# A change to a kernel

A Trainium2 kernel in raw Bass. Each change is traced through the code before it is run; then its result is given, and at the end why.

## The inputs

From the reference program:

~~~python
kernel_name = 'mk_adaln_d1_jaxref_r4_a2eb44'
~~~

The reference program's inputs, by name, type and shape:

~~~text
L0_attn_x: float32 [8, 1024, 256]
L0_attn_wq: float32 [256, 256]
L0_attn_aq: float32 [16, 256]
L0_attn_bq: float32 [256, 16]
L0_attn_wk: float32 [256, 256]
L0_attn_ak: float32 [16, 256]
L0_attn_bk: float32 [256, 16]
L0_attn_wv: float32 [256, 256]
L0_attn_av: float32 [16, 256]
L0_attn_bv: float32 [256, 16]
L0_attn_wo: float32 [256, 256]
L0_attn_ao: float32 [16, 256]
L0_attn_bo: float32 [256, 16]
L0_ffn_Wg: float32 [4, 256]
L0_ffn_bg: float32 [4]
L0_ffn_Wi: float32 [1024, 256]
L0_ffn_Wo: float32 [256, 1024]
L0_ffn_A: float32 [4, 4, 256]
L0_ffn_B: float32 [4, 1024, 4]
L0_c: float32 [8, 256]
L0_wmod: float32 [256, 1536]
~~~

## The kernel

This version passes the check below. Parts that the changes do not touch are left out, as marked.

~~~python
from contextlib import ExitStack
# ... lines 2 to 7 stand in the diff
ACT = mybir.ActivationFunctionType
AX = mybir.AxisListType
P = 128
DH = 16
HG = 4
# ... lines 13 to 15 left out
KS = SPLIT * DH
# ... lines 17 to 27 left out
UNITS = attention_units()
NU = len(UNITS)
GROUPS = 4
MAX_BANKS = 3
# ... lines 32 to 53 left out
def pe_cost(step):
    if step[0] == "mx":
# ... lines 56 to 62 stand in the diff
    steps = max_steps()
    if 0 < k < LATE_MAXIMA or first_batch and g == 0 and k < LATE_MAXIMA:
# ... lines 65 to 71 left out
def opened(name, *a):
    steps = [(name, *a)]
    while steps[-1][0] in GOES_ON:
        steps.append((GOES_ON[steps[-1][0]], *a))
    return steps + [("vs", *a)] * (name == "va")
# ... lines 77 to 96 stand in the diff
        spare = [opened(*p) for p in pj[len(PJ_UNITS):]] * pre
        dense = ffn
# ... lines 99 to 105 stand in the diff
                slots[u] += opened(*p)
            for i, u in enumerate(V_UNITS):
                slots[u] += opened("va", i)
        else:
            for i in range(STAT_PARTS):
# ... lines 111 to 135 stand in the diff
        c, kt = UNITS[k]
        mx = unit_maxima(u, pre and not post, lead)
        following = []
        if u + 1 < GROUPS * NU or lead:
            following = score_steps((u + 1) // NU % 2, *UNITS[(u + 1) % NU])
        if k in HALF_READ and (pre or g < 2):
# ... lines 142 to 147 stand in the diff
            held = [together.pop()]
        begun = len([s for s in together if s[0] in ("fb", "fa")])
# ... lines 150 to 153 left out
        beside = chains[u]
# ... lines 155 to 161 left out
            if s[0] == "mx" and s[2:] == max_steps()[-1]:
# ... lines 163 to 168 left out
    at = {s: i for i, s in enumerate(plan)}
    if pre:
# ... lines 171 to 189 stand in the diff
def chain_steps(names):
    parts = {"ls": STAT_PARTS, "ln": NORM_PARTS, "ro": ROUTE_PARTS}
    return [(n, i) for n in names for i in range(parts[n[:2]])]
# ... lines 193 to 214 stand in the diff
            plan += [(name, half, ft + i) for i in range(2) for name in ("fa", "fx")]
            plan += [("fb", half, ft + i) for i in range(2)]
        plan += [s for t in range(4) for s in opened("wa", half, t)]
# ... lines 218 to 223 stand in the diff
        names.append(f"bank{bank}")
    if step[0] in DENSE and step[0] not in GOES_ON or step[0] in CLOSES:
# ... lines 226 to 254 left out
        bank = None
# ... lines 256 to 259 left out
        elif s in open_at:
# ... lines 261 to 269 left out
def walk(eng, batches, run, late=None, passes=(), until=None):
    counts = {}
    bank_next = [0]
    def phase(plan, it):
        steps, bank_next[0] = with_banks(plan, bank_next[0])
        held_back = []
        for s, bank in steps:
            def done(name, now=dict(counts)):
                return now.get(name, 0)
# ... lines 279 to 286 left out
            for n in tallied(s, bank):
# ... lines 288 to 294 stand in the diff
    phase(body_plan(pre=True, post=False, lead=True, ahead=True), 0)
    for it in range(1, batches - 1):
        phase(body_plan(pre=True, post=True, lead=True, ahead=it + 2 < batches), it)
    phase(body_plan(pre=False, post=True, lead=False, ahead=False), batches - 1)
    phase(epilogue_plan(), batches)
# ... lines 300 to 305 stand in the diff
    F = Wi.shape[0]
    E, RK, _ = A.shape
    T = S // P
    KC = D // P
    FT = F // P
    HB = S // 2
# ... lines 312 to 315 left out
    out_t = out.rearrange("b (t p) d -> b t p d", p=P)
# ... lines 317 to 329 stand in the diff
        bg_b = sb("bg_b", [P, E])
        prio = sb("prio", [P, T, E])
        mod_t = sb("mod_t", [P, NB, 8])
# ... lines 333 to 352 stand in the diff
        ratio_b = sb("ratio_b", [P, 2, HB])
        low_st = sb("low_st", [P, 2, S], BF16)
# ... lines 355 to 364 left out
        nt = sb("nt", [P, 4, T])
# ... lines 366 to 371 left out
        x2n = hid[:, :, :].rearrange("p a b -> p (a b)")[:, 0:T * D].rearrange("p (t d) -> p t d", t=T)
        hid_f = hid[:, :, :].rearrange("p a b -> p (a b)")
        wi_raw = hid_f[:, 0:FT * D].rearrange("p (t d) -> p t d", t=FT)
        wo_raw = hid_f[:, FT * D:2 * FT * D].rearrange("p (t f) -> p t f", t=KC)
# ... lines 376 to 398 stand in the diff
        dense = ctx.enter_context(nc.psum_tensor("dense", [P, 2, HB], F32))
# ... lines 400 to 410 left out
        v_d = nc.dram_tensor("values_scratch", [2, S, D], F32, kind="Internal").ap()
# ... lines 412 to 421 left out
        gates_out = sem("gates_out")
# ... lines 423 to 427 left out
        norm1_ready = sem("norm1_ready")
        norm2_ready = sem("norm2_ready")
        norm_chain = sem("norm_chain")
        dense_full = sem("dense_full")
# ... lines 432 to 437 stand in the diff
        part3_ready = sem("part3_ready")
        rows_chain = sem("rows_chain")
        ROW_LINKS = 2 * ROW_QUERIES + 2
        blank_out = sem("blank_out")
        stack_in = [[sem(f"stack_in{s}{half}") for half in range(2)] for s in range(2)]
        parts_out = [sem(f"parts_out{i}") for i in range(2)]
# ... lines 444 to 453 left out
        v_out = [sem(f"v_out{i}") for i in range(2)]
        vg_in = [sem(f"vg_in{i}") for i in range(2)]
        pv_done = sem("pv_done")
        ov_free = sem("ov_free")
# ... lines 458 to 467 left out
        WNAMES = "qkvo"
        NORM_LINKS = 2 * T + 1 + 2 + 3 * 3 + 1
# ... lines 470 to 473 left out
        def _(sp):
# ... lines 475 to 493 left out
            def run(step, done, it, bank):
                kind, *a = step
                db, db_b = dense_bank(bank)
                if kind == "xin":
                    after(sp, dense_full, done("full"))
                    sp.dma_start(xin[:, :, :], x_t[(done("xin") + 1) % NB]).then_inc(xin_in, 16)
                elif kind == "xl":
# ... lines 501 to 509 stand in the diff
                elif kind == "ps":
                    ot, later = a
                    sp.wait_ge(part3_ready, done("pj") - later)
                    for s in range(2):
# ... lines 514 to 520 stand in the diff
                    after(sp, scores_ready, done("qk"))
                    sp.wait_ge(parts_out[ot], done(f"ps{ot}") * (2 * 16))
                    rows = slice(lower * HG * DH, (lower + 1) * HG * DH)
                    cols = slice(half * HB, (half + 1) * HB)
                    sp.wait_ge(blank_out, 16)
# ... lines 526 to 533 left out
                elif kind == "vs":
                    i = a[0]
# ... lines 536 to 542 stand in the diff
                    for i in range(2):
                        sp.wait_ge(v_out[i], 16 * done(f"vs{i}"))
                    sp.wait_ge(consts_ready, 7)
                    rows = v_d[done("vg") // GROUPS % 2].rearrange("(t p) d -> p t d", p=P)
                    for j in range(HG):
                        head = slice((HG * g + j) * DH, (HG * g + j + 1) * DH)
                        sp.dma_start(v_g[:, g % 2, :, j, 0:DH], rows[:, :, head]).then_inc(vg_in[g % 2], 16)
# ... lines 550 to 561 left out
        def _(pool):
# ... lines 563 to 601 left out
            def run(step, done, it, bank):
                kind, *a = step
                if kind == "qk":
                    slot, ch, kt, h0, heads = a
                    if kt // 4 == ch and h0 + heads == HG:
                        par = UNITS.index((ch, kt)) % 2
                        pool.wait_ge(exp_done, done("qk") + 1)
                        after(pool, fenced, done("qk diagonal"))
                        nc.gpsimd.tensor_tensor(fence[:, 0:1], fence[:, 1:2], fence[:, 2:3],
                                                ALU.mult).then_inc(fenced, 1)
                        tri = probs[:, par, :, 0:P]
                        nc.gpsimd.affine_select(
                            out=tri, in_=tri, compare_op=ALU.is_ge, fill=0.0, base=0,
# ... lines 615 to 625 stand in the diff
                    nc.gpsimd.tensor_tensor(hid[:, ft, :], hid[:, ft, :], second[:, ft % 2, :],
                                            ALU.add).then_inc(hid_ready, 1)
                elif kind == "op":
                    i = a[0]
                    half = i // 2
                    pool.wait_ge(x1_in[half], 16 * done(f"xl{half}"))
                    pool.wait_ge(dense_free[bank], done(f"bank{bank}"))
# ... lines 633 to 642 left out
        def _(pe):
            def setup(i, db, db_b):
# ... lines 645 to 692 left out
                elif i == 17:
                    pe.wait_ge(expert_in, 16 * (1 + E))
                    for k in range(KC):
                        last = nc.tensor.transpose(db[:, k * 32:(k + 1) * 32], r_raw[0:32, k * P:(k + 1) * P],
                                                   ident[0:32, 0:32])
                elif i == 18:
                    pe.wait_ge(setup_chain, 17)
                    for t in range(FT):
# ... lines 701 to 719 stand in the diff
                return last
            def run(step, done, it, bank):
                kind, *a = step
                db, db_b = dense_bank(bank)
# ... lines 724 to 756 left out
                elif kind == "pv":
# ... lines 758 to 760 left out
                    if kt == 0:
                        after(pe, ov_free, done("ov"))
                        pe.wait_ge(vg_in[slot], HG * 16 * done(f"vg{slot}"))
                    pe.wait_ge(exp_done, done("scored") + len(score_steps(slot, ch, kt)))
                    if kt // 4 == ch:
                        pe.wait_ge(masked, done("pv diagonal") + 1)
                    for j in range(HG):
                        last = nc.tensor.matmul(ov[32 * j:32 * j + 32, HB - n:HB], v_g[:, slot, kt, j, :],
                                                probs[:, par, j, 0:n],
# ... lines 770 to 778 stand in the diff
                    nc.tensor.matmul(db[:, :], b_stack[0:KS, ft * P:(ft + 1) * P],
                                     low_st[0:KS, 0, half * HB:(half + 1) * HB], start=False,
                                     stop=True).then_inc(base_full, 1)
                elif kind == "fb":
                    half, ft = a
                    pe.wait_ge(relu_done, done("fb") + 1)
# ... lines 785 to 787 left out
                elif kind == "w":
                    half, t = a
                    for ft in range(FT // 2, FT):
                        if t == 0 and ft in (FT // 2, FT - 2):
                            pe.wait_ge(hid_ready, done("fb") - (2 if ft < FT - 2 else 0))
                        last = nc.tensor.matmul(db[:, 0:D], hid[:, ft, t * P:(t + 1) * P], wo_t[:, ft, :],
                                                start=False, stop=(ft == FT - 1))
                    last.then_inc(dense_full, 1)
                elif kind in DENSE:
                    if needs_all(step):
                        evacuated(pe, done)
                    else:
                        after(pe, dense_free[bank], done(f"bank{bank}"))
# ... lines 801 to 811 stand in the diff
                        k, half = divmod(a[0], 2)
# ... lines 813 to 819 stand in the diff
                    elif kind == "mt":
                        pe.wait_ge(route_ready, done("routed"))
                        for t in range(T):
                            last = nc.tensor.transpose(db_b[0:KS, t * P:(t + 1) * P],
                                                       low_w[:, a[0], t].rearrange("p s n -> p (s n)"), ident_b[:, :])
                    elif kind == "nm":
                        pe.wait_ge(negm_split, done("ms"))
                        for t in range(T):
# ... lines 828 to 837 stand in the diff
                            for j in range(4):
                                last = nc.tensor.matmul(db[32 * j:32 * j + 32, 0:D], rout_t[:, k, :],
                                                        c_t[:, k, j * D:(j + 1) * D],
                                                        start=(k == 0), stop=(k == KC - 1))
                    elif kind == "rx":
                        for s in range(2):
# ... lines 844 to 849 stand in the diff
                        half, t = a
                        for ft in range(FT // 2):
                            if (t, ft) == (0, 0):
                                pe.wait_ge(hid_ready, done("fb") - FT // 2)
# ... lines 854 to 859 left out
        def _(act):
            def setup(i, db, db_b, done):
                if i == 0:
                    act.wait_ge(cond_in, 16)
                    nc.scalar.activation(c_sig[0:NB, :], c_raw[0:NB, :], ACT.Exp, scale=-1.0).then_inc(cond_exp, 1)
                act.wait_ge(dense_full, done("full") + 1)
                if i == 0:
                    return nc.scalar.copy(cond_t, db[:, 0:KC * NB].rearrange("p (k b) -> p k b", k=KC))
                if i == 1:
                    return nc.scalar.copy(mod_t[:, :, :].rearrange("p b n -> p n b"),
                                          db[:, 0:8 * NB].rearrange("p (n b) -> p n b", b=NB))
                if i == 2:
                    return nc.scalar.copy(gate_raw[0:NB, :], db[0:NB, :])
                if i <= 4:
# ... lines 874 to 880 stand in the diff
                if i <= 16:
                    return nc.scalar.copy(wo_t[:, 2 * (i - 13):2 * (i - 13) + 2, :],
                                          db[:, :].rearrange("p (k d) -> p k d", k=2))
                if i == 17:
                    return nc.scalar.copy(rout_t[:, :, :], db[:, 0:KC * 32].rearrange("p (k n) -> p k n", k=KC))
                if i == 18:
                    return nc.scalar.copy(b_stack[0:KS, :], db_b[0:KS, :])
            def run(step, done, it, bank):
                kind, *a = step
                db, db_b = dense_bank(bank)
                if kind == "qk":
# ... lines 892 to 896 left out
                    act.wait_ge(scores_ready, done("qk") + 1)
                    nc.scalar.activation(probs[:, par, h0:h0 + heads, 0:n],
                                         st[:, score_bank(ch, kt, h0), 0:heads * n].rearrange("p (j q) -> p j q", q=n),
                                         ACT.Exp, scale=SCORE_SCALE).then_inc(exp_done, 1)
# ... lines 901 to 907 stand in the diff
                        act.wait_ge(route_diff, done("routed") + 1)
                        nc.scalar.activation(rv[:, 1], rv[:, 0], ACT.Exp).then_inc(route_exp, 1)
                    return
                if kind == "su":
                    if a[0] == 1:
                        act.wait_ge(rows_chain, ROW_LINKS)
                        for i, stack in enumerate((q_st, k_st)):
# ... lines 915 to 921 stand in the diff
                    return
                if kind not in ("t1", "t2", "pj", "vp", "ct", "rt", "mt", "rb", "fx", "nm"):
# ... lines 924 to 949 stand in the diff
                    nc.scalar.copy(c_t[:, k, half * HB:(half + 1) * HB], db[:, :]).then_inc(dense_free[bank], 1)
                elif kind == "rt":
                    nc.scalar.copy(rout_sb[:, :], db[:, 0:D]).then_inc(dense_free[bank], 1)
                elif kind == "mt":
                    nc.scalar.copy(low_st[0:KS, a[0], :], db_b[0:KS, :]).then_inc(dense_free[bank], 1)
                elif kind == "rb":
                    nc.scalar.copy(ratio_b[:, a[0], :], db[:, :]).then_inc(dense_free[bank], 1)
# ... lines 957 to 960 left out
        def _(dve):
# ... lines 962 to 1030 left out
            def route(n, i):
# ... lines 1032 to 1079 left out
                else:
# ... lines 1081 to 1089 left out
                    nc.vector.tensor_tensor(stack[:, :, 5, :], left, stack[:, :, 2, :],
                                            ALU.subtract).then_inc(route_ready, 1)
                assert k[0] == (5, 9, 14, 15, 18, ROUTE_LINKS)[i], k[0]
            def run(step, done, it, bank):
# ... lines 1094 to 1099 stand in the diff
                        setup_gates()
                        dve.wait_ge(consts_ready, 7)
                    elif a[0] == N_PROJECTION_SETUP:
                        setup_expert()
                elif kind == "ls1":
                    if a[0] == 0:
                        dve.wait_ge(xin_in, 16 * (done("ls1 all") + 1))
                    norm_stats(xin, a[0])
                elif kind in ("ln1", "ln2"):
                    if a[0] == 0:
# ... lines 1110 to 1113 left out
                        else:
# ... lines 1115 to 1126 stand in the diff
                elif kind == "ro":
                    if a[0] == 0:
# ... lines 1129 to 1142 left out
                elif kind == "ms":
                    dve.wait_ge(max_free, done("mx"))
                    nc.vector.tensor_tensor(negm[:, 4:T, :], negm[:, 4:T, :], negm_left[:, :, :],
                                            ALU.min).then_inc(negm_ready, 1)
                    dve.wait_ge(negm_ready, done("ms") + 1)
                    nc.vector.tensor_copy(m_w[:, :, :, 0], negm[:, :, :]).then_inc(negm_hi, 1)
                    dve.wait_ge(negm_hi, done("ms") + 1)
                    nc.vector.tensor_tensor(m_w[:, :, :, 1], negm[:, :, :], m_w[:, :, :, 0],
# ... lines 1151 to 1157 stand in the diff
                    nc.vector.tensor_tensor(rest[:, par, :], db[:, :], dst[:, 0, :],
                                            ALU.subtract).then_inc(dense_free[bank], 1)
                    dve.wait_ge(dense_free[bank], done(f"bank{bank}"))
                    nc.vector.tensor_copy(dst[:, 1, :], rest[:, par, :]).then_inc(part2_ready, 1)
                elif kind == "ce":
                    g, ch = a
# ... lines 1164 to 1211 left out
def kernel(**inputs):
# ... lines 1213 to 1217 left out
    for name in _INS:
        a = np.ascontiguousarray(inputs[name])
        arrays[f"in_{name}"] = a
        args.append(nc.dram_tensor(f"in_{name}", a.shape, mybir.dt.from_np(a.dtype), kind="ExternalInput").ap())
    x = inputs["L0_attn_x"]
    args.append(nc.dram_tensor("out_x", x.shape, F32, kind="ExternalOutput").ap())
# ... lines 1224 to 1226 left out
~~~

## The check

Each version is built for the chip and then run in the instruction-level simulator with its race detector on. The run must end, and the outputs must be finite and agree with the reference within bounds. A version can fail by a data race, a semaphore race, a deadlock, NaN or inf, wrong values, a read of memory that it has not written, or a refusal by the build. The simulator fills memory that was never written with NaN and refuses most reads of bytes that still belong to an earlier tile. The race detector takes semaphore waits and drains, with what follows from them, as order. Queue order serves between TensorE's matmuls and transposes, except in the row-tile case below; on another engine it does not order a compute instruction's write after an earlier compute instruction's read, whatever the distance. It also counts as data races, when nothing orders them, two engines on one PSUM bank and 32-partition quadrant, reads included; two matmuls from different row tiles of one tiling mode into one bank and quadrant; and two Pool instructions in which different Q7 cores both read or both write the same 16 partitions, the cores being counted from each operand's start partition. A wait on an engine's compute instruction covers its earlier compute instructions. Most reads of SBUF or PSUM bytes last written under another tensor's name are refused, padding included.

## Change 1, to the kernel above

~~~diff
--- before.py
+++ after.py
@@ -2,6 +2,7 @@
 import concourse.bass as bass
 from concourse import mybir
 F32 = mybir.dt.float32
+F32R = mybir.dt.float32r
 BF16 = mybir.dt.bfloat16
 I32 = mybir.dt.int32
 ALU = mybir.AluOpType
@@ -56,7 +57,7 @@
         _, _, _, heads, qt, chunk = step
         return max_keys(qt, chunk) * heads / 2.4
     return {"ct": 520, "oa": 875, "op": 875, "t1": 520, "t2": 520, "rt": 1000, "rx": 200, "mt": 500, "rb": 300,
-            "pa": 875, "pj": 875, "va": 875, "vp": 875, "fa": 875, "fx": 1095, "fb": 220, "wa": 875, "w": 875,
+            "pa": 640, "pj": 640, "va": 680, "vp": 680, "fa": 640, "fx": 860, "fb": 220, "wa": 875, "w": 875,
             "ce": 500, "nm": 600}.get(step[0], 0)
 def unit_maxima(u, first_batch, lead):
     g, k = divmod(u, NU)
@@ -77,20 +78,30 @@
 def body_plan(pre, post, lead, ahead):
     slots = {u: [] for u in range(GROUPS * NU)}
     chains = {u: [] for u in range(GROUPS * NU)}
+    begins = {u: [] for u in range(GROUPS * NU)}
     pj = [("pa", w, ot, half) for ot in range(2) for half in range(2) for w in "qk"]
     extra = {}
     if post:
         slots[1] += [("ct", i) for i in range(4)]
         for i in range(4):
             slots[2 + i] += opened("oa", i)
-            chains[4 + i].append(("ls2", i))
-        for i, u in enumerate((7, 8, 8, 8, 9, 9, 9)):
+            chains[5 + i].append(("ls2", i))
+        for i, u in enumerate((9, 9, 9, 10, 10, 11, 11)):
             chains[u].append(("ln2", i))
-        slots[10] += [("t2", i) for i in range(4)]
-        slots[11] += [("rt",), ("rx",)]
-        for i, u in enumerate((12, 12, 13, 13, 14, 14)):
+        slots[12] += [("t2", i) for i in range(4)]
+        if pre:
+            for half in range(2):
+                chains[half].append(("hs", half))
+            for i in range(4):
+                begins[3 + i].append(("hl", i))
+        for i in range(4):
+            begins[14 + i].append(("ch", i))
+            begins[16 + i].append(("cs", i))
+        slots[13] += [("rt",), ("rx",)]
+        for i, u in enumerate((14, 15, 16, 17, 18, 19)):
             chains[u].append(("ro", i))
-        slots[16] += [("mt", v) for v in range(2)] + [("rb", half) for half in range(2)]
+        for i, p in enumerate((("mt", 0), ("mt", 1), ("rb", 0), ("rb", 1))):
+            slots[21 + i * pre].append(p)
         ffn = []
         for half in range(2):
             ffn += [opened("fa", half, ft) for ft in range(8)] + [opened("wa", half, t) for t in range(4)]
@@ -99,7 +110,7 @@
         for at, q in zip(PJ_SLOTS, spare):
             dense = dense[:at] + [q] + dense[at:]
         for i, q in enumerate(dense):
-            slots[17 + 30 * i // len(dense)] += q
+            slots[21 + 26 * i // len(dense)] += q
     if pre:
         if post:
             for u, p in zip(PJ_UNITS, pj):
@@ -111,25 +122,27 @@
                 chains[i // 2].append(("ls1", i))
             for i in range(NORM_PARTS):
                 chains[2 + i // 4].append(("ln1", i))
-            slots[4] += [("t1", i) for i in range(4)] + [("xin",)]
+            slots[4] += [("t1", i) for i in range(4)]
+            chains[5] += [("hs", half) for half in range(2)]
+            for i in range(4):
+                begins[6 + i].append(("hl", i))
             for i, p in enumerate(pj):
-                slots[5 + 2 * i] += opened(*p)
+                slots[8 + 2 * i if i < 4 else 23 + i] += opened(*p)
             for i in range(4):
-                slots[6 + 2 * i] += opened("va", i)
+                slots[10 + i] += opened("va", i)
         extra[PS_UNITS[0]] = ("ps", 0, 0)
         extra[PS_UNITS[1]] = ("ps", 1, 0)
-    if ahead and post:
-        extra[3] = ("xin",)
     if ahead:
+        extra[31] = ("xin",)
         for i in range(STAT_PARTS):
-            chains[39 + i // 2].append(("ls1", i))
+            chains[35 + i].append(("ls1", i))
         for i in range(NORM_PARTS):
-            chains[41 + i // 2].append(("ln1", i))
+            chains[42 + i // 2].append(("ln1", i))
         slots[46] += [("t1", i) for i in range(4)]
     plan = []
     if post:
         plan.append(("xl", 1))
-    extra[34] = ("xl", 0)
+    extra[37] = ("xl", 0)
     held = []
     for u in range(GROUPS * NU):
         g, k = divmod(u, NU)
@@ -142,6 +155,7 @@
             plan.append(("rs", g % 2, HALF_READ.index(k), (g + 2) % GROUPS))
         if u in extra:
             plan.append(extra[u])
+        plan += begins[u]
         together = held + slots[u]
         held = []
         if together and together[-1][0] == "fb" and u + 1 < GROUPS * NU:
@@ -171,19 +185,23 @@
         assert at["vp", 3] < at["vg", 0]
         assert at["rs", 1, 1, GROUPS - 1] < at["ps", 1, 0] < at["rs", 1, 0, 1]
         assert at["pj", "k", 0, 1] < at["ps", 0, 0] < at["rs", 0, 0, 0] and at["pj", "k", 1, 1] < at["ps", 1, 0]
+        assert at["ps", 0, 0] < at["pa", "q", 1, 0]
+    if post:
+        assert at["rb", 1] < at["fa", 0, 0] and at["w", 0, 3] < at["xl", 0]
     if ahead:
         assert at["vp", 3] < at["t1", 0] and at["ln1", NORM_PARTS - 1] < at["t1", 0]
+        assert at["vp", 3] < at["xin",] and at["pj", "k", 1, 1] < at["xin",]
     if post:
         assert at["op", 3] < at["ls2", 3] and at["ln2", NORM_PARTS - 1] < at["t2", 0]
         assert at["rx",] < at["ro", 0] and at["ro", ROUTE_PARTS - 1] < at["mt", 0]
     return plan
-POOL_IDLE = frozenset("mx pv qk nm ce ov vg ms rs t1 t2 ls1 ls2 ln1 ln2 ro ct rt rx".split())
+POOL_IDLE = frozenset("mx pv qk nm ce ov vg ms rs t1 t2 ls1 ls2 ln1 ro ct rt rx hs".split())
 LATE_MAXIMA = 9
 SHORT_STEPS = 10
-PJ_UNITS = (0, 6, 10, 11, 15)
-PJ_SLOTS = (5, 9, 13)
-V_UNITS = (7, 8, 12, 13)
-PS_UNITS = (17, 36)
+PJ_UNITS = ()
+PJ_SLOTS = (0, 1, 2, 3, 9, 10, 11, 12)
+V_UNITS = (10, 15, 19, 20)
+PS_UNITS = (25, 38)
 STAT_PARTS = 4
 NORM_PARTS = 7
 ROUTE_PARTS = 6
@@ -193,22 +211,23 @@
 def prologue_plan():
     pj = [[s for half in range(2) for w in "qk" for s in opened("pa", w, ot, half)] for ot in range(2)]
     plan = [("su", i) for i in range(N_PROJECTION_SETUP)]
-    plan += chain_steps(("ls1", "ln1")) + [("t1", i) for i in range(4)] + [("xin",)]
+    plan += chain_steps(("ls1", "ln1")) + [("t1", i) for i in range(4)]
+    plan += [s for half in range(2) for s in (("hs", half), ("hl", 2 * half), ("hl", 2 * half + 1))] + [("xin",)]
     values = [opened("va", i) for i in range(4)]
     plan += values[0] + values[1] + pj[0] + [("ps", 0, 0)]
     plan += values[2] + values[3] + [("rs", g, half, g) for g in range(2) for half in range(2)] + [("vg", 0)]
-    plan += pj[1][:6] + [("su", N_PROJECTION_SETUP)]
-    beside = [pj[1][6:]] + [[("su", i)] for i in range(N_PROJECTION_SETUP + 1, N_SETUP)]
+    plan += [("su", i) for i in range(N_PROJECTION_SETUP, N_SETUP)]
     mx = [("mx", 0, *s) for s in max_steps()]
-    for i, s in enumerate(beside):
-        plan += s + mx[4 * i:4 * i + 4]
-    assert 4 * len(beside) >= len(mx)
+    tiles = len(pj[1]) // 2
+    for i in range(tiles):
+        plan += mx[len(mx) * i // tiles:len(mx) * (i + 1) // tiles] + pj[1][2 * i:2 * i + 2]
     plan += [("ms",), ("ps", 1, 0), ("nm", 0)] + score_steps(0, *UNITS[0])
     return plan
 def epilogue_plan():
     plan = [("xl", 1), ("ce", GROUPS - 1, 1)] + [("ct", i) for i in range(4)]
     plan += [s for i in range(4) for s in opened("oa", i)]
-    plan += chain_steps(("ls2", "ln2")) + [("t2", i) for i in range(4)] + [("rt",), ("rx",)] + chain_steps(("ro",))
+    plan += chain_steps(("ls2", "ln2")) + [("t2", i) for i in range(4)] + [("rt",), ("rx",)]
+    plan += [("ch", i) for i in range(4)] + [("cs", i) for i in range(4)] + chain_steps(("ro",))
     plan += [("mt", v) for v in range(2)] + [("rb", half) for half in range(2)]
     for half in range(2):
         for ft in range(0, 8, 2):
@@ -218,6 +237,7 @@
     return plan
 N_PROJECTION_SETUP = 9
 N_SETUP = 19
+SPLIT_SETUP = (5, 6, 7, 9, 10, 11, 12)
 def tallied(step, bank):
     names = [step[0]]
     if step[0] in DENSE:
@@ -288,7 +308,9 @@
                 counts[n] = counts.get(n, 0) + 1
             if s[0] in ("mt", "rb"):
                 counts["turned"] = counts["full"]
-            if s[0] in ("vp", "rx"):
+            if s[0] == "rt":
+                counts["rt full"] = counts["full"]
+            if s[0] in ("vp", "rx", "t1", "t2"):
                 counts[f"{s[0]} bank{bank}"] = counts[f"bank{bank}"]
         assert not held_back
     phase(prologue_plan(), -1)
@@ -300,6 +322,8 @@
 def after(eng, sem, value):
     if value > 0:
         eng.wait_ge(sem, value)
+def of_half(count, half):
+    return (count - 1) // 4 * 4 + 2 * half + 2
 def adaln_block(nc, x, wq, aq, bq, wk, ak, bk, wv, av, bv, wo, ao, bo, Wg, bg, Wi, Wo, A, Bm, c, wmod, out):
     NB, S, D = x.shape
     R = aq.shape[0]
@@ -317,13 +341,20 @@
     with ExitStack() as ctx:
         def sb(name, shape, dt=F32):
             return ctx.enter_context(nc.sbuf_tensor(name, shape, dt))
+        def shared(name, shape, rounded, rounded_shape):
+            with nc.sbuf_tensor(name, shape, F32) as whole:
+                at = whole
+            return at, sb(rounded, rounded_shape, F32R)
         def sem(name):
             return ctx.enter_context(nc.semaphore(name))
         ident = sb("ident", [P, P])
         ident_b = sb("ident_b", [P, P], BF16)
         causal_rows = sb("causal_rows", [P, 2, P], BF16)
-        w_t = sb("w_t", [P, 4, KC, D])
-        wi_t = sb("wi_t", [P, KC, F])
+        w_hi = sb("w_hi", [P, 3, KC, D], F32R)
+        w_out = sb("w_out", [P, KC, D])
+        w_lo = sb("w_lo", [P, 3, KC, D], F32R)
+        wi_t = sb("wi_t", [P, KC, F], F32R)
+        wi_lo = sb("wi_lo", [P, KC, F], F32R)
         wo_t = sb("wo_t", [P, FT, D])
         rout_t = sb("rout_t", [P, KC, 32])
         b_stack = sb("b_stack", [P, F], BF16)
@@ -333,20 +364,20 @@
         mod1 = sb("mod1", [P, 4])
         mod2 = sb("mod2", [P, 4])
         gates_b = sb("gates_b", [P, 2 * D])
-        xin = sb("xin", [P, T, D])
+        xin, xin_r = shared("xin", [P, T, D], "xin_r", [P, T * D])
         x1 = sb("x1", [P, T, D])
-        h_t = sb("h_t", [P, KC, S])
+        h_t, h_lo = shared("h_t", [P, KC, S], "h_lo", [P, KC, S])
         ctx_n = sb("ctx_n", [P, T, D])
-        c_t = sb("c_t", [P, KC, S])
-        v_rows = sb("v_rows", [P, 2, 2, D])
+        c_t, c_lo = shared("c_t", [P, KC, S], "c_lo", [P, KC, S])
+        c_hi = sb("c_hi", [P, KC, S], F32R)
         v_g = sb("v_g", [P, 2, T, HG, 32])
-        q_part = sb("q_part", [P, 2, 3, S], BF16)
-        k_part = sb("k_part", [P, 2, 3, S], BF16)
+        q_part = sb("q_part", [P, 3, S], BF16)
+        k_part = sb("k_part", [P, 3, S], BF16)
         rest = sb("rest", [P, 2, HB])
         q_st = sb("q_st", [P, 2, HG, S], BF16)
         k_st = sb("k_st", [P, 2, HG, S], BF16)
         probs = sb("probs", [P, 2, HG, HB])
-        o_sb = sb("o_sb", [P, 2, HB])
+        o_sb = sb("o_sb", [P, HB])
         hid = sb("hid", [P, FT, HB])
         second = sb("second", [P, 2, HB])
         ob = sb("ob", [P, 2, D])
@@ -376,23 +407,27 @@
         probs_f = probs[:, :, :, :].rearrange("p a b c -> p (a b c)")
         wmod_sb = probs_f[:, 0:KC * 6 * D].rearrange("p (k n) -> p k n", k=KC)
         a_pad = probs_f[:, KC * 6 * D:KC * 6 * D + 4 * D].rearrange("p (m d) -> p m d", m=4)
-        qp_f = q_part[:, :, :, :].rearrange("p a b c -> p (a b c)").bitcast(F32)
-        w_raw = qp_f[:, 0:4 * KC * D].rearrange("p (m t d) -> p m t d", m=4, t=KC)
-        bt_pad = qp_f[:, 2048:2048 + 4 * D].rearrange("p (m d) -> p m d", m=4)
-        kp_f = k_part[:, :, :, :].rearrange("p a b c -> p (a b c)").bitcast(F32)
-        b_raw = kp_f[:, 0:128].rearrange("p (m t r) -> p m t r", m=4, t=KC)
+        w_raw = ctx_n[:, :, :].rearrange("p t d -> p (t d)").rearrange("p (m t d) -> p m t d", m=4, t=KC)
+        x1_f = x1[:, :, :].rearrange("p t d -> p (t d)")
+        bt_pad = x1_f[:, 0:4 * D].rearrange("p (m d) -> p m d", m=4)
+        b_raw = x1_f[:, 4 * D:4 * D + 128].rearrange("p (m t r) -> p m t r", m=4, t=KC)
+        cond_t = x1_f[:, 1152:1152 + KC * NB].rearrange("p (k b) -> p k b", k=KC)
+        gate_raw = x1_f[:, 1280:1280 + 2 * D]
         low_f = low_st[:, :, :].rearrange("p a b -> p (a b)").bitcast(F32)
         eb_raw = low_f[:, 0:FT * DH].rearrange("p (t n) -> p t n", t=FT)
         eb_rest = low_f[:, FT * DH:2 * FT * DH].rearrange("p (t n) -> p t n", t=FT)
         r_raw = low_f[:, 2 * FT * DH:2 * FT * DH + D]
         eb_w = low_st[:, 1, 0:FT * KS].rearrange("p (t s n) -> p t s n", t=FT, s=SPLIT)
-        c_raw = kp_f[:, 1280:1536]
-        c_sig = kp_f[:, 1536:1792]
-        c_sil = kp_f[:, 1792:2048]
-        cond_t = kp_f[:, 2048:2048 + KC * NB].rearrange("p (k b) -> p k b", k=KC)
-        gate_raw = kp_f[:, 2304:2304 + 2 * D]
-        gate_abs = o_sb[:, 0, :]
-        gate_sgn = o_sb[:, 1, :]
+        second_f = second[:, :, :].rearrange("p a b -> p (a b)")
+        c_raw = second_f[:, 0:D]
+        c_sig = second_f[:, D:2 * D]
+        c_sil = second_f[:, 2 * D:3 * D]
+        gate_abs = ratio_b[:, 0, :]
+        gate_sgn = ratio_b[:, 1, :]
+        v_rows = [f.rearrange("p (a t d) -> p a t d", a=2, t=2)
+                  for f in (second_f, hid_f[:, T * D:T * D + 4 * D])]
+        h_hi = [f.rearrange("p (h k n) -> p h k n", h=2, k=KC)
+                for f in (c_hi[:, :, :].rearrange("p k n -> p (k n)"), xin_r[:, :])]
         st = ctx.enter_context(nc.psum_tensor("st", [P, SCORE_BANKS, HB], F32))
         ov = ctx.enter_context(nc.psum_tensor("ov", [P, HB], F32))
         mxs = ctx.enter_context(nc.psum_tensor("mxs", [P, MAX_BANKS, HB], F32))
@@ -432,6 +467,11 @@
         dense_free = [sem(f"dense_free{i}") for i in range(2)]
         base_full = sem("base_full")
         relu_done = sem("relu_done")
+        weight_hi = sem("weight_hi")
+        h_high = sem("h_high")
+        h_split = sem("h_split")
+        c_high = sem("c_high")
+        c_split = sem("c_split")
         part1_ready = sem("part1_ready")
         rest_ready = sem("rest_ready")
         part2_ready = sem("part2_ready")
@@ -501,9 +541,9 @@
                     half = a[0]
                     batch = done(f"xl{half}")
                     sp.wait_ge(out_ready, done("w") + 1)
+                    sp.wait_ge(gates_out, 16)
                     rows = slice(half * T // 2, (half + 1) * T // 2)
                     sp.dma_start(x1[:, rows, :], x_t[batch][:, rows, :]).then_inc(x1_in[half], 16)
-                    sp.wait_ge(gates_out, 16)
                     cols = slice(half * D, (half + 1) * D)
                     sp.dma_start(gates_b[:, cols], gates_d[batch, cols].partition_broadcast(P)
                                  ).then_inc(gates_in[half], 16)
@@ -514,7 +554,7 @@
                         for half in range(2):
                             after(sp, stack_in[s][half], done(f"rs{s}{half}") * ((2 * SPLIT + 1) * 16))
                     for dst, src in ((q_d, q_part), (k_d, k_part)):
-                        sp.dma_start(dst[ot], src[:, ot, :, :]).then_inc(parts_out[ot], 16)
+                        sp.dma_start(dst[ot], src[:, :, :]).then_inc(parts_out[ot], 16)
                 elif kind == "rs":
                     slot, half, g = a
                     ot, lower = divmod(g, 2)
@@ -536,7 +576,7 @@
                     for b in range(2):
                         after(sp, dense_free[b], done(f"vp bank{b}"))
                     rows = v_d[done("vs") // 4 % 2].rearrange("(t p) d -> p t d", p=P)
-                    sp.dma_start(rows[:, 2 * i:2 * i + 2, :], v_rows[:, i % 2]).then_inc(v_out[i % 2], 16)
+                    sp.dma_start(rows[:, 2 * i:2 * i + 2, :], v_rows[it >= 0][:, i % 2]).then_inc(v_out[i % 2], 16)
                 elif kind == "vg":
                     g = a[0]
                     after(sp, pv_done, done("pv") - VG_UNIT - 1)
@@ -615,11 +655,35 @@
                             pattern=[[0, HG], [1, P]], channel_multiplier=-1).then_inc(masked, 1)
                 elif kind == "pj":
                     which, ot, half = a
-                    dst = (q_part if which == "q" else k_part)[:, ot, :, half * HB:(half + 1) * HB]
+                    dst = (q_part if which == "q" else k_part)[:, :, half * HB:(half + 1) * HB]
                     par = 0 if which == "q" else 1
                     pool.wait_ge(part2_ready, done("pj") + 1)
                     nc.gpsimd.tensor_tensor(dst[:, 2, :], rest[:, par, :], dst[:, 1, :],
                                             ALU.subtract).then_inc(part3_ready, 1)
+                elif kind == "hl":
+                    half, k = divmod(a[0], 2)
+                    cols = slice(half * HB, (half + 1) * HB)
+                    pool.wait_ge(h_high, of_half(KC * done("hs"), half))
+                    nc.gpsimd.tensor_tensor(h_lo[:, k, cols], h_t[:, k, cols], h_hi[it >= 0][:, half, k, :].bitcast(F32),
+                                            ALU.subtract).then_inc(h_split, 1)
+                elif kind == "ln2" and a[0] >= 3:
+                    pool.wait_ge(norm_chain, (done("normed") + 1) * NORM_LINKS)
+                    for t in range(2 * a[0] - 6, 2 * a[0] - 4):
+                        last = nc.gpsimd.tensor_scalar(x2n[:, t, :], x1[:, t, :], nt[:, 1, t:t + 1],
+                                                       nt[:, 3, t:t + 1], ALU.mult, ALU.add)
+                    last.then_inc(norm2_ready, 1)
+                elif kind in ("ch", "cs"):
+                    half, k = divmod(a[0], 2)
+                    cols = slice(half * HB, (half + 1) * HB)
+                    if kind == "ch":
+                        for i in range(2):
+                            after(pool, dense_free[i], done(f"t2 bank{i}"))
+                        nc.gpsimd.tensor_copy(c_hi[:, k, cols], c_t[:, k, cols]).then_inc(c_high, 1)
+                    else:
+                        pool.wait_ge(dense_full, done("rt full"))
+                        pool.wait_ge(c_high, done("cs") + 1)
+                        nc.gpsimd.tensor_tensor(c_lo[:, k, cols], c_t[:, k, cols], c_hi[:, k, cols].bitcast(F32),
+                                                ALU.subtract).then_inc(c_split, 1)
                 elif kind == "fb":
                     half, ft = a
                     pool.wait_ge(dense_free[bank], done(f"bank{bank}"))
@@ -701,19 +765,32 @@
                         last = nc.tensor.transpose(db_b[0:KS, t * P:(t + 1) * P],
                                                    eb_w[:, t].rearrange("p s n -> p (s n)"), ident_b[:, :])
                 return last
-            def project(db, k, which, ot, half):
-                return nc.tensor.matmul(db[:, :], w_t[:, WNAMES.index(which), k, ot * P:(ot + 1) * P],
-                                        h_t[:, k, half * HB:(half + 1) * HB], start=(k == 0), stop=(k == KC - 1))
-            def token_rows(db, n, kind, i):
-                src, m = (h_t, 2) if kind == "vp" else (c_t, 3)
+            def project(db, k, which, ot, half, it):
+                high, low = h_hi[it >= 0][:, half, k, :], h_lo[:, k, half * HB:(half + 1) * HB]
+                m, cols = WNAMES.index(which), slice(ot * P, (ot + 1) * P)
+                for i, (w, h) in enumerate(((w_hi, high), (w_hi, low), (w_lo, high))):
+                    last = nc.tensor.matmul(db[:, :], w[:, m, k, cols], h, start=(k == 0 and i == 0),
+                                            stop=(k == KC - 1 and i == 2))
+                return last
+            def value_rows(db, n, i, it):
                 t = 2 * i + n
                 for k in range(KC):
-                    last = nc.tensor.matmul(db[:, n * D:(n + 1) * D], src[:, k, t * P:(t + 1) * P],
-                                            w_t[:, m, k, :], start=(k == 0), stop=(k == KC - 1))
+                    high = h_hi[it >= 0][:, t // 4, k, t % 4 * P:(t % 4 + 1) * P]
+                    low = h_lo[:, k, t * P:(t + 1) * P]
+                    for j, (h, w) in enumerate(((high, w_hi), (high, w_lo), (low, w_hi))):
+                        last = nc.tensor.matmul(db[:, n * D:(n + 1) * D], h, w[:, 2, k, :],
+                                                start=(k == 0 and j == 0), stop=(k == KC - 1 and j == 2))
+                return last
+            def output_rows(db, n, i):
+                t = 2 * i + n
+                for k in range(KC):
+                    last = nc.tensor.matmul(db[:, n * D:(n + 1) * D], c_t[:, k, t * P:(t + 1) * P],
+                                            w_out[:, k, :], start=(k == 0), stop=(k == KC - 1))
                 return last
             def hidden(db, k, half, ft):
-                nc.tensor.matmul(db[:, :], wi_t[:, k, ft * P:(ft + 1) * P], c_t[:, k, half * HB:(half + 1) * HB],
-                                 start=(k == 0), stop=False)
+                rows, cols = slice(ft * P, (ft + 1) * P), slice(half * HB, (half + 1) * HB)
+                for i, (w, c) in enumerate(((wi_t, c_hi), (wi_t, c_lo), (wi_lo, c_hi))):
+                    nc.tensor.matmul(db[:, :], w[:, k, rows], c[:, k, cols], start=(k == 0 and i == 0), stop=False)
             def turned(db, f):
                 for t in range(4):
                     last = nc.tensor.transpose(db[:, t * P:(t + 1) * P], f(t), ident[:, :])
@@ -770,9 +847,11 @@
                                                 start=(kt == 0), stop=(kt == 4 * ch + 3))
                     last.then_inc(pv_done, 1)
                 elif kind == "pj":
-                    project(db, 1, *a).then_inc(dense_full, 1)
-                elif kind in ("vp", "op"):
-                    token_rows(db, 1, kind, *a).then_inc(dense_full, 1)
+                    project(db, 1, *a, it).then_inc(dense_full, 1)
+                elif kind == "vp":
+                    value_rows(db, 1, *a, it).then_inc(dense_full, 1)
+                elif kind == "op":
+                    output_rows(db, 1, *a).then_inc(dense_full, 1)
                 elif kind == "fx":
                     half, ft = a
                     hidden(db, 1, half, ft)
@@ -801,11 +880,11 @@
                     if kind == "su":
                         last = setup(a[0], db, db_b)
                     elif kind == "t1":
-                        k, half = divmod(a[0], 2)
+                        half, k = divmod(a[0], 2)
                         pe.wait_ge(norm1_ready, APPLIED * (done("ls1 all") - 1) + 2 * half + 2)
                         last = turned(db, lambda t: xin[:, 4 * half + t, k * P:(k + 1) * P])
                     elif kind == "t2":
-                        k, half = divmod(a[0], 2)
+                        half, k = divmod(a[0], 2)
                         pe.wait_ge(norm2_ready, APPLIED * (done("ls2 all") - 1) + 2 * half + 2)
                         last = turned(db, lambda t: x2n[:, 4 * half + t, k * P:(k + 1) * P])
                     elif kind == "ct":
@@ -813,7 +892,7 @@
                         last = turned(db, lambda t: ctx_n[:, 4 * half + t, k * P:(k + 1) * P])
                     elif kind == "ce":
                         pe.wait_ge(ov_free, done("ov"))
-                        last = turned(db, lambda t: o_sb[:, a[1], t * P:(t + 1) * P])
+                        last = turned(db, lambda t: o_sb[:, t * P:(t + 1) * P])
                     elif kind == "rb":
                         pe.wait_ge(route_ready, done("routed"))
                         last = turned(db, lambda t: ratio_w[:, 4 * a[0] + t, :])
@@ -828,10 +907,15 @@
                             last = nc.tensor.transpose(db_b[0:2 * HG, t * P:(t + 1) * P],
                                                        m_w[:, t].rearrange("p j s -> p (j s)"), ident_b[:, :])
                     elif kind == "pa":
-                        project(db, 0, *a)
+                        pe.wait_ge(h_split, of_half(done("hl"), a[2]))
+                        project(db, 0, *a, it)
                         return
-                    elif kind in ("va", "oa"):
-                        token_rows(db, 0, "vp" if kind == "va" else "op", *a)
+                    elif kind == "va":
+                        pe.wait_ge(h_split, of_half(done("hl"), a[0] // 2))
+                        value_rows(db, 0, *a, it)
+                        return
+                    elif kind == "oa":
+                        output_rows(db, 0, *a)
                         return
                     elif kind == "rt":
                         for k in range(KC):
@@ -844,6 +928,7 @@
                             last = nc.tensor.transpose(db[:, s * P:(s + 1) * P], rout_sb[:, s * P:(s + 1) * P],
                                                        ident[:, :])
                     elif kind == "fa":
+                        pe.wait_ge(c_split, of_half(done("cs"), a[0]))
                         hidden(db, 0, *a)
                         return
                     elif kind == "wa":
@@ -874,7 +959,8 @@
                     return nc.scalar.mul(bt_pad[0:R, 2 * (i - 3):2 * (i - 3) + 2, :],
                                          db[0:R, :].rearrange("p (m d) -> p m d", m=2), LORA_SCALE)
                 if i <= 8:
-                    return nc.scalar.copy(w_t[:, i - 5, :, :], db[:, :].rearrange("p (k d) -> p k d", k=KC))
+                    return nc.scalar.copy(w_hi[:, i - 5, :, :] if i < 8 else w_out[:, :, :],
+                                          db[:, :].rearrange("p (k d) -> p k d", k=KC))
                 if i <= 12:
                     k, half = divmod(i - 9, 2)
                     return nc.scalar.copy(wi_t[:, k, half * HB:(half + 1) * HB], db[:, :])
@@ -901,7 +987,7 @@
                     return
                 if kind == "ov":
                     act.wait_ge(pv_done, done("pv"))
-                    nc.scalar.copy(o_sb[:, a[0], :], ov[:, :]).then_inc(ov_free, 1)
+                    nc.scalar.copy(o_sb[:, :], ov[:, :]).then_inc(ov_free, 1)
                     return
                 if kind == "ro":
                     if a[0] == 0:
@@ -915,7 +1001,7 @@
                             act.dma_start(stack[KS:P, :, :, :].rearrange("p s j (t n) -> p (s j t) n", n=P),
                                           causal_rows[KS:P, i, :].unsqueeze(1).broadcast_to([P - KS, 2 * HG * T, P])
                                           ).then_inc(ones_ready, 16)
-                    setup(a[0], db, db_b, done).then_inc(dense_free[bank], 1)
+                    setup(a[0], db, db_b, done).then_inc(weight_hi if a[0] in SPLIT_SETUP else dense_free[bank], 1)
                     if a[0] == 5:
                         act.wait_ge(setup_chain, 10)
                         act.dma_start(gates_d, gate_raw[0:NB, :]).then_inc(gates_out, 16)
@@ -924,26 +1010,27 @@
                     return
                 if kind == "fx":
                     half, ft = a
+                    if (half, ft) == (0, FT // 2):
+                        for i in range(2):
+                            after(act, v_out[i], 16 * done(f"vs{i}"))
                     act.wait_ge(base_full, done("fx") + 1)
                     nc.scalar.activation(hid[:, ft, :], db[:, :], ACT.Relu).then_inc(relu_done, 1)
                     return
                 act.wait_ge(dense_full, done("full") + 1)
                 if kind in ("t1", "t2"):
-                    k, half = divmod(a[0], 2)
+                    half, k = divmod(a[0], 2)
                     dst, mod = (h_t, mod1) if kind == "t1" else (c_t, mod2)
                     nc.scalar.activation(dst[:, k, half * HB:(half + 1) * HB], db[:, :], ACT.Identity,
                                          scale=mod[:, 2 + k:3 + k], bias=mod[:, k:k + 1]).then_inc(dense_free[bank], 1)
                 elif kind == "pj":
                     which, ot, half = a
-                    dst = (q_part if which == "q" else k_part)[:, ot, :, half * HB:(half + 1) * HB]
-                    if isinstance(it, int) and it < 0:
-                        act.wait_ge(gates_out, 16)
-                        act.wait_ge(blank_out, 16)
-                    after(act, parts_out[ot], done(f"ps{ot}") * (2 * 16))
+                    dst = (q_part if which == "q" else k_part)[:, :, half * HB:(half + 1) * HB]
+                    for i in range(2):
+                        after(act, parts_out[i], done(f"ps{i}") * (2 * 16))
                     nc.scalar.copy(dst[:, 0, :], db[:, :]).then_inc(part1_ready, 1)
                 elif kind == "vp":
                     after(act, v_out[a[0] % 2], 16 * done(f"vs{a[0] % 2}"))
-                    nc.scalar.copy(v_rows[:, a[0] % 2],
+                    nc.scalar.copy(v_rows[it >= 0][:, a[0] % 2],
                                    db[:, :].rearrange("p (t d) -> p t d", t=2)).then_inc(dense_free[bank], 1)
                 elif kind == "ct":
                     k, half = divmod(a[0], 2)
@@ -1094,6 +1181,17 @@
                 kind, *a = step
                 db, db_b = dense_bank(bank)
                 if kind == "su":
+                    if a[0] in SPLIT_SETUP:
+                        dve.wait_ge(weight_hi, SPLIT_SETUP.index(a[0]) + 1)
+                        if a[0] < N_PROJECTION_SETUP:
+                            m = a[0] - 5
+                            nc.vector.tensor_tensor(w_lo[:, m, :, :], db[:, :].rearrange("p (k d) -> p k d", k=KC),
+                                                    w_hi[:, m, :, :].bitcast(F32), ALU.subtract).then_inc(dense_free[bank], 1)
+                        else:
+                            k, half = divmod(a[0] - N_PROJECTION_SETUP, 2)
+                            cols = slice(half * HB, (half + 1) * HB)
+                            nc.vector.tensor_tensor(wi_lo[:, k, cols], db[:, :], wi_t[:, k, cols].bitcast(F32),
+                                                    ALU.subtract).then_inc(dense_free[bank], 1)
                     if a[0] == 0:
                         setup_before()
                     elif a[0] == 3:
@@ -1115,12 +1213,18 @@
                             nc.vector.tensor_copy(mod2[:, :], mod_t[:, it - 1, 4:8])
                     if a[0] < 3:
                         normalise(done("normed"), a[0])
-                    else:
-                        src, dst, ready = (xin, xin, norm1_ready) if kind == "ln1" else (x1, x2n, norm2_ready)
+                    elif kind == "ln1":
                         for t in range(2 * a[0] - 6, 2 * a[0] - 4):
-                            last = nc.vector.tensor_scalar(dst[:, t, :], src[:, t, :], nt[:, 1, t:t + 1],
+                            last = nc.vector.tensor_scalar(xin[:, t, :], xin[:, t, :], nt[:, 1, t:t + 1],
                                                            nt[:, 3, t:t + 1], ALU.mult, ALU.add)
-                        last.then_inc(ready, 1)
+                        last.then_inc(norm1_ready, 1)
+                elif kind == "hs":
+                    half = a[0]
+                    for i in range(2):
+                        after(dve, dense_free[i], done(f"t1 bank{i}"))
+                    for k in range(KC):
+                        nc.vector.tensor_copy(h_hi[it >= 0][:, half, k, :], h_t[:, k, half * HB:(half + 1) * HB]
+                                              ).then_inc(h_high, 1)
                 elif kind == "ls2":
                     dve.wait_ge(x1_ready, done("op"))
                     norm_stats(x1, a[0])
@@ -1151,7 +1255,7 @@
                                             ALU.subtract).then_inc(negm_split, 1)
                 elif kind == "pj":
                     which, ot, half = a
-                    dst = (q_part if which == "q" else k_part)[:, ot, :, half * HB:(half + 1) * HB]
+                    dst = (q_part if which == "q" else k_part)[:, :, half * HB:(half + 1) * HB]
                     par = 0 if which == "q" else 1
                     dve.wait_ge(part1_ready, done("pj") + 1)
                     after(dve, part3_ready, done("pj") - 1)
~~~

### Trace

1. Hunks in order.
 - Dtype: `F32R` added. `pe_cost`: costs only.
 - `body_plan`: new `begins`; new steps `hs`, `hl`, `ch`, `cs`; units moved. The prologue is reordered; the epilogue gains `ch` and `cs`.
 - Counters: `rt full`, `t1 bank`, `t2 bank`; helper `of_half`.
 - Buffers: `w_t` becomes `w_hi`, `w_lo`, `w_out`. `wi_lo`, `c_hi` are new. `shared` pairs are `xin/xin_r`, `h_t/h_lo`, `c_t/c_lo`. `q_part`, `k_part`, `o_sb` are halved. Setup views move into `ctx_n`, `x1`, `second`, `ratio_b`; `v_rows` moves into `second` and `hid`.
 - Semaphores: `weight_hi`, `h_high`, `h_split`, `c_high`, `c_split`.
 - SP: `gates_out` wait moved before the x1 load. Pool: `hl`, late `ln2`, `ch`, `cs`. PE: three-product matmuls. ACT: split setup, `fx` wait, `pj` waits. DVE: `w_lo`, `wi_lo`, `hs`.

2. `of_half`. In the prologue `hl 0` sees done("hs")=1, count 2: (1)//4*4+0+2=2, the two increments of half 0. `hl 2` sees count 4: 0+2+2=4. In batch n (from 1) the full count is 4n, giving 4(n-1)+2 and 4(n-1)+4. `pa` takes half `a[2]`, `va` takes `a[0] // 2` (rows 2i, 2i+1, and t//4 agrees), `fa` takes `a[0]`. All match four increments per batch.

3. Does `h_lo` overwrite `h_t` before its readers finish? `hs` waits on `dense_free` for both t1 banks, so ACT's writes are done. It copies a half to `h_hi`; `hl` waits for that half's `h_high` and then writes the same bytes as `h_lo`. PE waits on `h_split` and reads under `h_lo`. No later read names `h_t` before the next t1. That t1, at unit 46 (for the prologue's `h_t`, at unit 4 of the next phase, behind the whole prologue), is written by ACT after `dense_full`; TensorE matmuls complete in program order according to the Trainium skill (the TensorE page), and for unit 46 the assert puts `vp 3` ahead. `pj` is ahead too, through `xin`. Closed.

4. `h_hi[it >= 0]`: prologue uses `c_hi`, later phases `xin_r`. Sizes: `c_hi` 2*1024 floats, `xin_r` 8*256=2048, viewed as 2*2*512=2048. `xin_r` overlays `xin`: `hs` follows t1's evacuation, so PE has read `xin`. The reload at unit 31 has `after(sp, dense_full, done("full"))`. With 24 FFN items and 8 projections, item 12 lands at 21+26*12//32=30, so every projection precedes unit 31. In it=0 the last is 23+7=30. Pool's reads in `hl` are covered, since PE waited on `h_split`. Closed.

5. `c_t/c_lo`: t2 writes `c_t`; `rt` and `ch` read it; `cs` overwrites. `cs` waits `dense_full` at "rt full" (rt in slot 13, cs from 16) and on `c_high` done("cs")+1. `rx` does not read `c_t`. `ch` waits t2's banks, whose fills follow the previous batch's `fa` on PE, so rewriting `c_hi` is ordered, the prologue's use of it included. In the epilogue `rt` precedes `ch`, `cs`, `ro`. Closed.

6. Do the FFN matmuls start before `rb`? With pre, `rb 1` is in slot 21+3=24 and the first `fa` is item 4: 21+26*4//32=24, appended after it. `w 0 3` is item 19: 21+15=36, before `xl 0` at 37. In the last phase item 11 lands at 32. The asserts hold.

7. `v_rows` in `hid`: floats 2048..3071, that is ft 4 and 5. `x2n` covers 0..2047, disjoint. ACT's vp write waits `dense_full`, after the previous `w` matmuls in PE order. `fx (0,4)` waits both `v_out`, with `vs` counted since the last V unit is 20. Prologue `v_rows` is in `second`, avoiding `wi_raw` and `wo_raw`. Its prior content `c_raw/c_sig/c_sil` is consumed by setup 0, before the value projections. First `fb` use of `second` comes in it=1, after `vg` waited on `v_out` and PE on `vg_in`. Closed.

8. Single `q_part`: for ot=1, ACT waits `parts_out[0]` at done("ps0")*32. In a middle phase ot=0 lands in units 21, 21, 22, 23, ps 0 at 25, the first ot=1 item (9) at 21+7=28. In it=0: 8..14, then 25, then 27. DVE and Pool follow through `part1_ready` and `part2_ready`. `ps 1` at 38 follows unit 30. `HALF_READ` is left out, but the asserts compare its units with the `ps` steps. Closed as far as printed.

9. Removed ACT waits on `gates_out` and `blank_out`: `gate_raw` now lives in x1, and `sp.wait_ge(gates_out, 16)` now precedes the x1 load. The other x1 views (`bt_pad`, `b_raw`, `cond_t`, ending before 1280; `gate_raw` ends at 1792 of 2048) are consumed in setup; SP has waited `dense_full` at `xin` earlier. The source of the blank DMA is left out. `rs` still waits on it, before any `xl`.

10. Split setup: ACT copies to `w_hi`, increments `weight_hi`; DVE waits index+1, subtracts one PSUM and one SBUF operand, increments `dense_free`. The two reads of the bank are thus ordered, and PE refills only after. Setup 8 is released by ACT, after PE had waited for setup 6 on that bank. A wait on setup 7's DVE increment covers 5 and 6, and t1 waits on both banks. Does DVE deadlock? `setup_gates` runs at setup 3, before the setup 5 split, so ACT's wait on `setup_chain` 10 stands ahead; `setup_expert` at 9 had previously preceded DVE work for `mx`, which PE needed before setup 10, so it cannot wait on a later setup. Closed.

11. Pool `ln2`: waits `(done("normed") + 1) * NORM_LINKS`; the tally of "normed" is left out. Four parts increment `norm2_ready`, two per half, matching PE's `2 * half + 2`. Could DVE rewrite `nt` early? With `ahead`, the next statistics wait on `xin_in`, that load waits on `dense_full`, and PE's t2 waited on Pool; without it they are the next `ls2`, which waits on `x1_ready` from Pool's later `op`. Pool's writes to `hid` follow `w` through `op`. All operands start at partition 0, so cores match.

12. Single `o_sb`: ACT rewrites it after `pv_done` of the next chunk's last unit. The position of `ce` is left out; a chunk spans at least four units, and `ce` precedes that last pv on PE if it stands anywhere within them.

13. Legality: Pool touches only SBUF in the new steps. Float32r operands are written by ACT, DVE or Pool under the float32r name and read under it or its bitcast. Each product group starts once and spans 512 columns at most. The value rows' second group clears bits only after the first group ended. Space: +6144 +8192 +8192 −4096 −12288 −2048 = +4096 bytes per partition; the total cannot be formed.

14. No fault is established. The riskiest access is the reload of `xin` over `xin_r`, closed by `after(sp, dense_full, done("full"))` with the assert on `pj k 1 1`. Residual risk sits in left-out lines: the blank source, the "normed" tally, the place of `ce`, and the space total. The forecast is a pass.

Verdict before the run: it passes the check (chance of passing: 75 in 100).

### Result

The version passed the check. It also gave the right result on a Trainium2 chip.

## Why change 1 passed

A near version failed with a data race:

~~~text
RaceCondition: Single-core race (core 0)
WRITE(ratio_b) without proper synchronization with prior op READ(ratio_b) which is DVE instruction #2501, but this WRITE is only synchronized with DVE instructions through #2498.
Prior Instruction I-28743 : DVE TensorScalarPtr wait:S[dense_full]>=507 out=[dt.float32@second_set+512:[[1024, 128], [1, 512]]] in=[dt.float32@dense_set:[[1024, 128], [1, 512]], 0, dt.float32@ratio_b_set:[[1024, 128], [1, 512]]] op0=AluOpType.max reverse0=False op1=AluOpType.mult reverse1=False apply_transpose=False is_tensor_scalar_addr=False is_scalar_tensor_tensor=True is_tensor_tensor_scan=False negate_second_output=False  update:S[dense_free0]++1
[cut]
~~~

From that version to this one:

~~~diff
--- before.py
+++ after.py
@@ -102,5 +102,5 @@
             chains[u].append(("ro", i))
         for i, p in enumerate((("mt", 0), ("mt", 1), ("rb", 0), ("rb", 1))):
-            slots[21 + i].append(p)
+            slots[21 + i * pre].append(p)
         ffn = []
         for half in range(2):
@@ -187,4 +187,6 @@
         assert at["pj", "k", 0, 1] < at["ps", 0, 0] < at["rs", 0, 0, 0] and at["pj", "k", 1, 1] < at["ps", 1, 0]
         assert at["ps", 0, 0] < at["pa", "q", 1, 0]
+    if post:
+        assert at["rb", 1] < at["fa", 0, 0] and at["w", 0, 3] < at["xl", 0]
     if ahead:
         assert at["vp", 3] < at["t1", 0] and at["ln1", NORM_PARTS - 1] < at["t1", 0]
~~~

The fragile place is the router hand-off in the last body phase, where `pre` is false. There `* pre` empties `spare`, so the 24 FFN items start at once: `slots[21 + 26 * i // len(dense)]` puts `fa 0 0` in unit 21, `fa 0 1` in 22 and `fa 0 2` in 23. With `slots[21 + i * pre]`, all four `mt`/`rb` steps go into unit 21, appended before the FFN items. With `pre`, `rb 1` sits in unit 24, and the first `fa` is item 4 of 32, also unit 24 and appended later.

The near version used `21 + i`, so in the last phase `rb 0` fell in unit 23, after two FFN tiles had been planned. The message shows a DVE read of `ratio_b` at offset 0, its result going to `second` at +512, the slot of an odd `ft`. That is likely tile 1 of half 0, and the unnamed write is likely ACT's `rb 0` copy, synchronized with DVE only through #2498, short of #2501. Those tiles would also have used the previous batch's ratios; the resulting values were not run.

The deciding rule comes from the message and the check: ACT's write needs a wait covering DVE's earlier read. The added `assert at["rb", 1] < at["fa", 0, 0]` enforces the plan order in each body phase with `post`.

The trace in hindsight. The forecast was right. Step 6 asked the deciding question, "Do the FFN matmuls start before `rb`?", but worked out the `rb` against first `fa` placement only with `pre`. For the last phase it computed only that item 11 lands at 32, leaving the rest to "The asserts hold". There `fa 0 0` is in unit 21 with all four router steps ahead of it, a placement the trace never worked out. The recounts agree: units 24, 30, 32 and 36, and +4096 bytes. Step 10 on `setup_expert`, step 11 on the "normed" tally and step 12 on `ce` rest on left-out lines. In the simulator, the pass settles the doubts listed in step 14: blank source, tally, `ce` and space.

To carry over. When a plan spreads producer steps over units by an index, place the first consumer separately for each variant of the phase, particularly the last one, where omitted filler steps pull the consumer forward.
